# Retimed slot tables for the interleaved layer-norm, gate and query/key steps of the ViT tower, with one added TensorE wait

A Trainium2 kernel in raw Bass, reviewed for correctness before it was run.

## The reference

~~~python
import numpy as np
import jax
import jax.numpy as jnp
def _softmax(x, axis=-1):
    return jax.nn.softmax(x, axis=axis)
def _gelu(x):
    return jax.nn.gelu(x, approximate=True)
def _silu(x):
    return jax.nn.silu(x)
def _sigmoid(x):
    return jax.nn.sigmoid(x)
def _layernorm(x, axis=-1, eps=1e-05):
    m = jnp.mean(x, axis=axis, keepdims=True)
    v = jnp.var(x, axis=axis, keepdims=True)
    return (x - m) / jnp.sqrt(v + eps)
def _scatter_add(tgt, idx, src, axis=0):
    return tgt.at[idx].add(src)
def _segment_sum(src, seg, n):
    return jax.ops.segment_sum(src, seg, n)
kernel_name = 'mk_vit_tower_cls_d1_tok_img512_r4_04ffef'
def setup_inputs(seed: int=0):
    np.random.seed(seed)
    _w = jnp.asarray
    def _rec_inputs():
        import jax
        import jax.numpy as jnp
        _rk = jax.random.key(seed)
        x = -0.000190493 + 0.999948 * jax.random.normal(jax.random.fold_in(_rk, 1), (64, 2, 104, 104), jnp.float32)
        cls_tok = 0.02 * jax.random.normal(jax.random.fold_in(_rk, 5), (1, 1, 128), jnp.float32)
        return (x, cls_tok)
    x, cls_tok = _rec_inputs()
    def _L0_tok_setup():
        import jax, jax.numpy as jnp
        import numpy as np
        HP = 4
        PATCH = 8
        EPS = 1e-07
        def _shifts(x):
            h, w = (x.shape[2], x.shape[3])
            pad2 = ((0, 0), (0, 0))
            left_up = jnp.pad(x[:, :, HP:, :w - HP], pad2 + ((0, HP), (HP, 0)))
            right_up = jnp.pad(x[:, :, HP:, HP:], pad2 + ((0, HP), (0, HP)))
            left_down = jnp.pad(x[:, :, :h - HP, :w - HP], pad2 + ((HP, 0), (HP, 0)))
            right_down = jnp.pad(x[:, :, :h - HP, HP:], pad2 + ((HP, 0), (0, HP)))
            return (left_up, right_up, left_down, right_down)
        key = jax.random.key(seed)
        k1, k2, k3, k4 = jax.random.split(key, 4)
        B, C, S = (128, 2, 104)
        embed_dim = 128
        x = jax.random.normal(k1, (B, C, S, S), dtype=jnp.float32)
        gamma = 1.0 + 0.05 * jax.random.normal(k2, (10, S, S), dtype=jnp.float32)
        beta = 0.05 * jax.random.normal(k3, (10, S, S), dtype=jnp.float32)
        W = 0.02 * jax.random.normal(k4, (embed_dim, 10, PATCH, PATCH), dtype=jnp.float32)
        b = jnp.zeros((embed_dim,), dtype=jnp.float32)
        return {'x': x, 'gamma': gamma, 'beta': beta, 'W': W, 'b': b}
    _L0_tok_all = _L0_tok_setup()
    _L0_tok_in = {k: v for k, v in _L0_tok_all.items() if k in ('gamma', 'beta', 'W', 'b')}
    del _L0_tok_all
    def _L0_attn_setup():
        import jax, jax.numpy as jnp
        import numpy as np
        def _gcn_norm(edge_index, n_nodes):
            loops = jnp.arange(n_nodes, dtype=edge_index.dtype)
            src = jnp.concatenate([edge_index[0], loops])
            dst = jnp.concatenate([edge_index[1], loops])
            deg = jnp.zeros((n_nodes,), jnp.float32).at[dst].add(1.0)
            dinv = jnp.where(deg > 0, jax.lax.rsqrt(deg), 0.0)
            norm = dinv[src] * dinv[dst]
            return (src, dst, norm)
        def _gcn_conv(h, W, b, src, dst, norm):
            m = h.shape[0]
            hw = h @ W
            msgs = hw[:, src, :] * norm[None, :, None]
            agg = jnp.zeros((m, h.shape[1], W.shape[1]), hw.dtype).at[:, dst, :].add(msgs)
            return agg + b
        key = jax.random.key(seed)
        ks = jax.random.split(key, 12)
        B, T, N, E, C = (32, 128, 128, 1024, 4)
        pred_len, n_marks = (64, 4)
        return {'x_enc': jax.random.normal(ks[0], (B, T, N), jnp.float32), 'x_mark_enc': jax.random.normal(ks[1], (B, T, n_marks), jnp.float32), 'x_dec': jax.random.normal(ks[2], (B, pred_len, N), jnp.float32), 'x_mark_dec': jax.random.normal(ks[3], (B, pred_len, n_marks), jnp.float32), 'edge_index': jax.random.randint(ks[4], (2, E), 0, N, jnp.int64 if jax.config.jax_enable_x64 else jnp.int32), 'W1': jax.random.normal(ks[5], (1, C), jnp.float32) * 0.1, 'b1': jax.random.normal(ks[6], (C,), jnp.float32) * 0.1, 'W2': jax.random.normal(ks[7], (C, C), jnp.float32) * 0.1, 'b2': jax.random.normal(ks[8], (C,), jnp.float32) * 0.1, 'Wp': jax.random.normal(ks[9], (N, N * (1 + C)), jnp.float32) * 0.02, 'bp': jax.random.normal(ks[10], (N,), jnp.float32) * 0.02}
    _L0_attn_all = _L0_attn_setup()
    _L0_attn_in = {k: v for k, v in _L0_attn_all.items() if k in ('x_mark_enc', 'x_dec', 'x_mark_dec', 'edge_index', 'W1', 'b1', 'W2', 'b2', 'Wp', 'bp')}
    del _L0_attn_all
    def _L0_ffn_setup():
        import jax, jax.numpy as jnp
        import numpy as np
        B, N, DIM = (1, 512, 128)
        DH, H = (64, 8)
        E, FF = (8, 512)
        def _layernorm(x, g, b, eps=1e-05):
            mu = jnp.mean(x, axis=-1, keepdims=True)
            var = jnp.mean(jnp.square(x - mu), axis=-1, keepdims=True)
            return (x - mu) * jax.lax.rsqrt(var + eps) * g + b
        def _l2norm(x, eps=1e-12):
            return x / jnp.sqrt(jnp.sum(jnp.square(x), axis=-1, keepdims=True) + eps)
        key = jax.random.key(seed)
        ks = jax.random.split(key, 12)
        g = lambda k, shape: jax.random.normal(k, shape, jnp.float32) * 0.02
        return {'x': jax.random.normal(ks[0], (B, N, DIM), jnp.float32), 'ln_g': jnp.ones((DIM,), jnp.float32), 'ln_b': jnp.zeros((DIM,), jnp.float32), 'Wq': g(ks[1], (DIM, DIM)), 'Wk': g(ks[2], (DIM, DIM)), 'Wv': g(ks[3], (DIM, DIM)), 'Wo': g(ks[4], (DIM, DIM)), 'qn_g': jnp.ones((DH,), jnp.float32), 'kn_g': jnp.ones((DH,), jnp.float32), 'gate_W': g(ks[5], (DIM, E)), 'gate_b': jnp.zeros((E,), jnp.float32), 'W1': g(ks[6], (E, DIM, FF)), 'b1': jnp.zeros((E, FF), jnp.float32), 'W2': g(ks[7], (E, FF, DIM)), 'b2': jnp.zeros((E, DIM), jnp.float32)}
    _L0_ffn_all = _L0_ffn_setup()
    _L0_ffn_in = {k: v for k, v in _L0_ffn_all.items() if k in ('ln_g', 'ln_b', 'Wq', 'Wk', 'Wv', 'Wo', 'qn_g', 'kn_g', 'gate_W', 'gate_b', 'W1', 'b1', 'W2', 'b2')}
    del _L0_ffn_all
    return {'x': x, 'cls_tok': cls_tok, 'L0_tok_gamma': _L0_tok_in['gamma'], 'L0_tok_beta': _L0_tok_in['beta'], 'L0_tok_W': _L0_tok_in['W'], 'L0_tok_b': _L0_tok_in['b'], 'L0_attn_x_mark_enc': _L0_attn_in['x_mark_enc'], 'L0_attn_x_dec': _L0_attn_in['x_dec'], 'L0_attn_x_mark_dec': _L0_attn_in['x_mark_dec'], 'L0_attn_edge_index': _L0_attn_in['edge_index'], 'L0_attn_W1': _L0_attn_in['W1'], 'L0_attn_b1': _L0_attn_in['b1'], 'L0_attn_W2': _L0_attn_in['W2'], 'L0_attn_b2': _L0_attn_in['b2'], 'L0_attn_Wp': _L0_attn_in['Wp'], 'L0_attn_bp': _L0_attn_in['bp'], 'L0_ffn_ln_g': _L0_ffn_in['ln_g'], 'L0_ffn_ln_b': _L0_ffn_in['ln_b'], 'L0_ffn_Wq': _L0_ffn_in['Wq'], 'L0_ffn_Wk': _L0_ffn_in['Wk'], 'L0_ffn_Wv': _L0_ffn_in['Wv'], 'L0_ffn_Wo': _L0_ffn_in['Wo'], 'L0_ffn_qn_g': _L0_ffn_in['qn_g'], 'L0_ffn_kn_g': _L0_ffn_in['kn_g'], 'L0_ffn_gate_W': _L0_ffn_in['gate_W'], 'L0_ffn_gate_b': _L0_ffn_in['gate_b'], 'L0_ffn_W1': _L0_ffn_in['W1'], 'L0_ffn_b1': _L0_ffn_in['b1'], 'L0_ffn_W2': _L0_ffn_in['W2'], 'L0_ffn_b2': _L0_ffn_in['b2']}
def reference(x, cls_tok, L0_tok_gamma, L0_tok_beta, L0_tok_W, L0_tok_b, L0_attn_x_mark_enc, L0_attn_x_dec, L0_attn_x_mark_dec, L0_attn_edge_index, L0_attn_W1, L0_attn_b1, L0_attn_W2, L0_attn_b2, L0_attn_Wp, L0_attn_bp, L0_ffn_ln_g, L0_ffn_ln_b, L0_ffn_Wq, L0_ffn_Wk, L0_ffn_Wv, L0_ffn_Wo, L0_ffn_qn_g, L0_ffn_kn_g, L0_ffn_gate_W, L0_ffn_gate_b, L0_ffn_W1, L0_ffn_b1, L0_ffn_W2, L0_ffn_b2):
    import jax
    import jax.numpy as jnp
    def _L0_tok_ref(x, gamma, beta, W, b):
        import jax, jax.numpy as jnp
        import numpy as np
        HP = 4
        PATCH = 8
        EPS = 1e-07
        def _shifts(x):
            h, w = (x.shape[2], x.shape[3])
            pad2 = ((0, 0), (0, 0))
            left_up = jnp.pad(x[:, :, HP:, :w - HP], pad2 + ((0, HP), (HP, 0)))
            right_up = jnp.pad(x[:, :, HP:, HP:], pad2 + ((0, HP), (0, HP)))
            left_down = jnp.pad(x[:, :, :h - HP, :w - HP], pad2 + ((HP, 0), (HP, 0)))
            right_down = jnp.pad(x[:, :, :h - HP, HP:], pad2 + ((HP, 0), (0, HP)))
            return (left_up, right_up, left_down, right_down)
        lu, ru, ld, rd = _shifts(x)
        concat = jnp.concatenate((x, lu, ru, ld, rd), axis=1)
        mean = jnp.mean(concat, axis=(1, 2, 3), keepdims=True)
        var = jnp.var(concat, axis=(1, 2, 3), keepdims=True)
        normed = (concat - mean) * jax.lax.rsqrt(var + EPS)
        normed = normed * gamma[None] + beta[None]
        y = jax.lax.conv_general_dilated(normed, W, window_strides=(PATCH, PATCH), padding='VALID', dimension_numbers=('NCHW', 'OIHW', 'NCHW'))
        y = y + b[None, :, None, None]
        B, E = (y.shape[0], y.shape[1])
        y = y.reshape(B, E, -1).transpose(0, 2, 1)
        return y
    def _L0_attn_ref(x_enc, x_mark_enc, x_dec, x_mark_dec, edge_index, W1, b1, W2, b2, Wp, bp):
        import jax, jax.numpy as jnp
        import numpy as np
        def _gcn_norm(edge_index, n_nodes):
            loops = jnp.arange(n_nodes, dtype=edge_index.dtype)
            src = jnp.concatenate([edge_index[0], loops])
            dst = jnp.concatenate([edge_index[1], loops])
            deg = jnp.zeros((n_nodes,), jnp.float32).at[dst].add(1.0)
            dinv = jnp.where(deg > 0, jax.lax.rsqrt(deg), 0.0)
            norm = dinv[src] * dinv[dst]
            return (src, dst, norm)
        def _gcn_conv(h, W, b, src, dst, norm):
            m = h.shape[0]
            hw = h @ W
            msgs = hw[:, src, :] * norm[None, :, None]
            agg = jnp.zeros((m, h.shape[1], W.shape[1]), hw.dtype).at[:, dst, :].add(msgs)
            return agg + b
        B, T, N = x_enc.shape
        src, dst, norm = _gcn_norm(edge_index, N)
        x = x_enc.reshape(B * T, N, 1)
        h = jax.nn.relu(_gcn_conv(x, W1, b1, src, dst, norm))
        h = _gcn_conv(h, W2, b2, src, dst, norm)
        gcn_output = h.reshape(B, T, N, -1)
        x_combined = jnp.concatenate([x_enc[..., None], gcn_output], axis=-1)
        x_combined = x_combined.reshape(B, T, -1)
        x_projected = x_combined @ Wp.T + bp
        return x_projected
    def _L0_ffn_ref(x, ln_g, ln_b, Wq, Wk, Wv, Wo, qn_g, kn_g, gate_W, gate_b, W1, b1, W2, b2):
        import jax, jax.numpy as jnp
        import numpy as np
        B, N, DIM = (1, 512, 128)
        DH, H = (64, 8)
        E, FF = (8, 512)
        def _layernorm(x, g, b, eps=1e-05):
            mu = jnp.mean(x, axis=-1, keepdims=True)
            var = jnp.mean(jnp.square(x - mu), axis=-1, keepdims=True)
            return (x - mu) * jax.lax.rsqrt(var + eps) * g + b
        def _l2norm(x, eps=1e-12):
            return x / jnp.sqrt(jnp.sum(jnp.square(x), axis=-1, keepdims=True) + eps)
        b, n, d = x.shape
        dh = qn_g.shape[0]
        h = d // dh
        hx = _layernorm(x, ln_g, ln_b)
        q = (hx @ Wq).reshape(b, n, h, dh).transpose(0, 2, 1, 3)
        k = (hx @ Wk).reshape(b, n, h, dh).transpose(0, 2, 1, 3)
        v = (hx @ Wv).reshape(b, n, h, dh).transpose(0, 2, 1, 3)
        scale = jnp.sqrt(jnp.float32(dh))
        q = _l2norm(q) * scale * qn_g
        k = _l2norm(k) * scale * kn_g
        scores = jnp.einsum('bhqd,bhkd->bhqk', q, k) * dh ** (-0.5)
        causal = jnp.tril(jnp.ones((n, n), bool))
        scores = jnp.where(causal, scores, jnp.finfo(scores.dtype).min)
        attn = jax.nn.softmax(scores, axis=-1)
        o = jnp.einsum('bhqk,bhkd->bhqd', attn, v)
        y = o.transpose(0, 2, 1, 3).reshape(b, n, d) @ Wo
        gate = jax.nn.softmax(y @ gate_W + gate_b, axis=-1)
        hid = jax.nn.gelu(jnp.einsum('bnd,edf->bnef', y, W1) + b1)
        eo = jnp.einsum('bnef,efd->bned', hid, W2) + b2
        out = jnp.einsum('bned,bne->bnd', eo, gate)
        return out
    h = _L0_tok_ref(x, L0_tok_gamma, L0_tok_beta, L0_tok_W, L0_tok_b)
    h = jnp.concatenate([jnp.broadcast_to(cls_tok, (h.shape[0], 1, h.shape[2])), h], axis=1)
    h = h + _L0_attn_ref(_layernorm(h, axis=-1), L0_attn_x_mark_enc, L0_attn_x_dec, L0_attn_x_mark_dec, L0_attn_edge_index, L0_attn_W1, L0_attn_b1, L0_attn_W2, L0_attn_b2, L0_attn_Wp, L0_attn_bp)
    h = h + _L0_ffn_ref(_layernorm(h, axis=-1), L0_ffn_ln_g, L0_ffn_ln_b, L0_ffn_Wq, L0_ffn_Wk, L0_ffn_Wv, L0_ffn_Wo, L0_ffn_qn_g, L0_ffn_kn_g, L0_ffn_gate_W, L0_ffn_gate_b, L0_ffn_W1, L0_ffn_b1, L0_ffn_W2, L0_ffn_b2)
    return h
_drawn_inputs = setup_inputs
def setup_inputs(seed=0):
    import zlib
    import numpy as np
    out = dict(_drawn_inputs(seed))
    spreads = {'L0_tok_b': (0.0, 0.1),
     'L0_ffn_ln_g': (1.0, 0.6),
     'L0_ffn_ln_b': (0.0, 0.8),
     'L0_ffn_qn_g': (1.0, 0.6),
     'L0_ffn_kn_g': (1.0, 0.6),
     'L0_ffn_gate_b': (0.0, 0.8),
     'L0_ffn_b1': (0.0, 0.603),
     'L0_ffn_b2': (0.0, 0.69)}
    factors = {'L0_attn_W1': 8.0,
     'L0_attn_b1': 8.0,
     'L0_attn_W2': 6.28,
     'L0_ffn_Wq': 8.0,
     'L0_ffn_Wk': 8.0,
     'L0_ffn_Wv': 8.0,
     'L0_ffn_Wo': 8.0,
     'L0_ffn_gate_W': 8.0,
     'L0_ffn_W1': 8.0,
     'L0_ffn_W2': 3.954}
    for name, (base, spread) in spreads.items():
        noise = np.random.default_rng([zlib.crc32(name.encode()), seed]).standard_normal(out[name].shape)
        drawn = base * np.exp(spread * noise) if base else spread * noise
        out[name] = jnp.asarray(drawn.astype(out[name].dtype))
    for name, factor in factors.items():
        out[name] = (out[name] * factor).astype(out[name].dtype)
    return out
~~~

## The kernel before

This version passed the check below.

Parts that the change does not touch are left out, as marked.

~~~python
from contextlib import ExitStack
import concourse.bass as bass
from concourse import mybir
F32 = mybir.dt.float32
F16 = mybir.dt.float16
I32 = mybir.dt.int32
ALU = mybir.AluOpType
ACT = mybir.ActivationFunctionType
AX = mybir.AxisListType
B, C, S = 64, 2, 104
HP, PATCH = 4, 8
NP = S // PATCH
FRAME = S + 2 * HP
NG1 = FRAME // PATCH
SHIFTS = 5
D = 128
TOK = NP * NP + 1
NB = 4
G = B // NB
T = NB * TOK
TH = T // 2
QC = TOK // 2
TILES = T // QC
H, DH = 2, 64
E, FF = 8, 512
CH = FF // D
SLOTS = E * CH
LAG = 3
NHID, NPART = 3, 4
EPS_TOK, EPS_LN, EPS_L2 = 1e-7, 1e-5, 1e-12
EDGES = 1024
EK = EDGES // 128
NST = 4
AREA = 22444
LN2_SLOTS = {"row2": 0, "cast2": 2, "hx": 0}
GATE_SLOTS = {"turn": 1, "turned": 0, "bias": 5, "init": 3}
QK_SLOTS = {"q": 7, "k": 9, "sums": 13, "root0": 11, "root1": 12, "root2": 13, "krow": 17, "kcast": 19, "kn": 17}
EARLY_SLOTS = {"fix0": 4, "fix1": 5, "fix2": 6, "fix3": 7, "mean": 11, "dev": 9, "sq": 12, "var": 15,
               "root0": 14, "root1": 15, "root2": 16, "row": 21, "cast": 23, "xn": 21, "edges": 26,
               "relu0": 26, "relu1": 27, "relu2": 28, "relu3": 29}
RSQRT_SEED = 0x5F3759DF
W_ROW = 6
MASKED = -1e30
COUNT = C * SHIFTS * S * S
KP = C * PATCH * PATCH
CELLS = NG1 * NG1
R1, R0 = 4, 3
COL_B1, COL_TB, COL_BP, COL_LNG, COL_LNB, COL_CLS, COL_QN, COL_KN = 0, 32, 33, 34, 35, 36, 37, 38
PACK_A = {"gamma": SHIFTS * NP * NP, "conv_w": SHIFTS * D}
PACK_B = {"beta": SHIFTS * NP * NP, "cols": 39, "scal": 28, "wp": 5 * D, "wv_t": D, "wo": D, "wq": D,
          "wk": D, "gate_w": E, "gate_b": E, "b2": D}
def vit_tower(nc, cells1, cells0, pack_a, pack_b, edge, w1, w2, out):
    with ExitStack() as ctx:
        def sb(name, shape, dt=F32):
            return ctx.enter_context(nc.sbuf_tensor(name, shape, dt))
        def sem(name):
            return ctx.enter_context(nc.semaphore(name))
        bank = [ctx.enter_context(nc.psum_tensor(f"pair{i}", [128, 2, 512], F32)) for i in range(4)]
        hid_ps = bank[0:2]
        eo_ps = bank[2]
        fr_ps = bank[3]
        def flat(pair):
            return pair[:, :, :].rearrange("p b n -> p (b n)")
        def halves(ps):
            return ps[:, :, 0:TH]
        def two(ap):
            return ap.rearrange("p (b n) -> p b n", b=2)
        ht = sb("ht", [128, B * TOK])
        ws = sb("ws", [128, 4 * SLOTS * D // 2])
        w1h, w1l, w2h, w2l = (ws[:, i * SLOTS * D // 2:(i + 1) * SLOTS * D // 2].bitcast(F16) for i in range(4))
        packs = {}
        for name, layout in (("pack_a", PACK_A), ("pack_b", PACK_B)):
            whole = sb(name + "_sb", [128, sum(layout.values())])
            packs[name] = whole
            o = 0
            for part, n in layout.items():
                packs[part] = whole[:, o:o + n]
                o += n
        gam, conv_w, beta, cols, scal = (packs[n] for n in ("gamma", "conv_w", "beta", "cols", "scal"))
        wp_t, wv_t, wo_s, wq_s, wk_s = (packs[n] for n in ("wp", "wv_t", "wo", "wq", "wk"))
        gate_ws, gate_bs, b2_s = packs["gate_w"], packs["gate_b"][0:QC, :], packs["b2"][0:E, :]
        area = sb("area", [128, AREA])
        stage_all = sb("stage_sb", [128, NST * FF])
        stage = [stage_all[:, i * FF:(i + 1) * FF] for i in range(NST)]
        ident = sb("ident", [128, 128])
        ident16 = sb("ident16", [128, 128], F16)
        mean_m = sb("mean_m", [128, 128])
        count_m = sb("count_m", [128, 128])
        ones_r = sb("ones_r", [1, 128])
        head_m = sb("head_m", [128, 128])
# ... lines 91 to 107 left out
        ROOTS = {"qk": slice(0, 4 * TILES), "ln1": slice(4 * TILES, 5 * TILES), "ln2": slice(5 * TILES, 6 * TILES)}
# ... lines 109 to 120 left out
        gate_dram = nc.dram_tensor("gate_scratch", (E, T), F32, kind="Internal").ap()
# ... lines 122 to 137 left out
        at[0] = 0
        dev, sq, h1 = take(T), take(T), take(4 * T)
        sqk, fix = h1[:, 0:T], h1[:, T:T + NB * NP * NP]
        xh, qs, kb, sqq = (take(T) for _ in range(4))
# ... lines 142 to 170 left out
        mean2_ps, dev2_ready, sq2_ready, var2_ps = map(sem, ("mean2_ps", "dev2_ready", "sq2_ready", "var2_ps"))
        hx_ready = sem("hx_ready")
        q_ps, q_ready, k_ps, k_ready = map(sem, ("q_ps", "q_ready", "k_ps", "k_ready"))
        ss_ready, ss_ps, kn_ready = map(sem, ("ss_ready", "ss_ps", "kn_ready"))
# ... lines 175 to 184 left out
        PREP_PE, PREP_ACT, PREP_DVE = 8, 9, 22
# ... lines 186 to 189 left out
        SCORE = H * 3 * QC
# ... lines 191 to 206 left out
        def _(sp):
# ... lines 208 to 229 left out
            for p in range(NP):
                load1(p + 1)
                load0(p)
                for i in weights_at(p):
                    load_weights(i)
            def gates(g, later=True):
                sp.wait_ge(gt_ready, g + 1)
                sp.dma_start(gate_dram, gt_t[:, :]).then_inc(gate_out, 16)
# ... lines 238 to 244 left out
            def store(g):
                sp.wait_ge(acc_step, E * (g + 1))
                sp.dma_start(out[:, bass.ds(g * T, T)], acc).then_inc(out_done, 16)
            gates(0, later=False)
            with sp.Fori(1, G) as g:
                store(g - 1)
                gates(g)
            store(G - 1)
            sp.wait_ge(out_done, 16 * G)
# ... lines 254 to 327 left out
        def _(act):
            act.dma_start(edge_i[:, :], edge).then_inc(edge_in, 16)
            act.dma_start(packs["pack_b"][:, :], pack_b).then_inc(pack_b_in, 16)
            def prep_evac(p):
                if p == 2:
                    act.wait_ge(pe_prep, 1)
                    nc.scalar.activation(conv_u[:, :], hid_ps[0][:, 0, 0:NP * NP], ACT.Copy).then_inc(act_prep, 1)
                    nc.scalar.activation(conv_b[:, :], hid_ps[0][:, 1, 0:NP * NP], ACT.Identity,
                                         bias=col(COL_TB)).then_inc(act_prep, 1)
                    act.wait_ge(dve_prep, 1)
                    nc.scalar.activation(deg[:, 1:2], deg[:, 0:1], ACT.Sqrt).then_inc(act_prep, 1)
# ... lines 339 to 341 left out
                if p == 5:
                    act.wait_ge(pe_prep, 6)
                    nc.scalar.activation(gcn_c[:, :], hid_ps[0][:, 0, 128:129], ACT.Identity,
                                         bias=col(COL_BP)).then_inc(act_prep, 1)
                    nc.scalar.activation(wvo[:, 0:D], hid_ps[0][:, 1, 0:D], ACT.Copy).then_inc(act_prep, 1)
                    nc.scalar.activation(wvo[:, D:2 * D], hid_ps[1][:, 1, 0:D], ACT.Copy).then_inc(act_prep, 1)
# ... lines 348 to 386 left out
            act.wait_ge(stat_step, 14)
            nc.scalar.activation(stat[:, 5 * B:6 * B], stat[:, 4 * B:5 * B], ACT.Sqrt, bias=eps[:, 0:1]).then_inc(act_stat, 1)
            def var_evac(g, kind, ready, n, scale, at):
                act.wait_ge(ready, g + 1)
                nc.scalar.activation(root_in[:, ROOTS[kind]], fr_ps[0:QC, 0, 0:n], ACT.Identity,
                                     bias=eps[0:QC, at:at + 1], scale=scale).then_inc(var_out[kind], 1)
            def row_evac(g, kind, rows):
                act.wait_ge(row_ps[kind], g + 1)
                nc.scalar.activation(two(fac[0:rows, :]), halves(fr_ps)[0:rows], ACT.Copy).then_inc(row_out[kind], 1)
            def early(g, step):
                if step == "sq":
                    act.wait_ge(dev_ready, g + 1)
                    nc.scalar.activation(sq, dev, ACT.Square).then_inc(sq_ready, 1)
                if step == "var":
                    var_evac(g, "ln1", var_ps, TILES, 1.0, 1)
                if step == "row":
                    row_evac(g, "ln1", 1)
                if step[:4] == "relu":
                    c = int(step[4])
                    act.wait_ge(g_ps, g + 1)
                    nc.scalar.activation(two(h1[:, c * T:(c + 1) * T]), halves(fr_ps), ACT.Relu,
                                         bias=scal[:, 4 + c:5 + c], scale=scal[:, c:c + 1]).then_inc(h1_ready, 1)
            def graph(g, step):
                if step == "sq2":
                    act.wait_ge(dev2_ready, g + 1)
                    nc.scalar.activation(sq, dev, ACT.Square).then_inc(sq2_ready, 1)
                if step == "var2":
                    var_evac(g, "ln2", var2_ps, TILES, 1.0 + EPS_LN, 2)
                if step == "row2":
                    row_evac(g, "ln2", 1)
            def queries_keys(g, step):
                if step == "q":
                    act.wait_ge(q_ps, g + 1)
                    nc.scalar.activation(two(sqq), halves(fr_ps), ACT.Square, bias=att_b[:, 0:1]).then_inc(ss_ready, 1)
                    nc.scalar.activation(two(qs), halves(fr_ps), ACT.Identity, bias=att_b[:, 3:4],
                                         scale=gq[:, 1:2]).then_inc(q_ready, 1)
                if step == "k":
                    act.wait_ge(k_ps, g + 1)
                    nc.scalar.activation(two(sqk), halves(fr_ps), ACT.Square, bias=att_b[:, 1:2]).then_inc(ss_ready, 1)
                    nc.scalar.activation(two(kb), halves(fr_ps), ACT.Identity, bias=att_b[:, 1:2]).then_inc(k_ready, 1)
                if step == "sums":
                    var_evac(g, "qk", ss_ps, 4 * TILES, 1.0, 3)
                if step == "krow":
                    row_evac(g, "qk", H)
            def values_evac(g, b, later):
# ... lines 432 to 436 left out
            def exps(g, b):
                act.wait_ge(nb_ready, g * (NB // 2) + b // 2 + 1)
                for c in range(2):
                    for h in range(H):
                        n = 4 * b + 2 * c + h
                        o0, w = score_at(h, c)
                        nc.scalar.activation(probs[:, b * SCORE + o0:b * SCORE + o0 + w],
                                             score_ps_at(b)[:, h, c * QC:c * QC + w], ACT.Exp,
                                             bias=nbias[:, n:n + 1], scale=rq[:, n:n + 1],
                                             accum_out=sm[:, n:n + 1]).then_inc(exp_ready, 1)
            def attention(g, later, ahead):
# ... lines 448 to 454 left out
                act.wait_ge(pv_ps, NB * (g + 1))
                nc.scalar.activation(two(y32), halves(hid_ps[0]), ACT.Identity, bias=att_b[:, 2:3]).then_inc(y_ready, 1)
                act.wait_ge(lg_step, 3 * (g + 1))
                nc.scalar.activation(lge[:, :], lg[:, :], ACT.Exp).then_inc(lge_ready, 1)
            def experts(g, slot):
# ... lines 460 to 463 left out
                nc.scalar.activation(two(hid[slot % NHID]), halves(hid_ps[slot % 2]), ACT.Gelu_apprx_tanh,
                                     bias=col(COL_B1 + slot)).then_inc(hid_ready, 1)
                if slot % 2:
                    if slot >= NPART:
                        act.wait_ge(chunk_used, n - NPART + 1)
                    nc.scalar.activation(two(hh[slot % NPART]), halves(hid_ps[slot % 2]), ACT.Gelu_apprx_tanh,
                                         bias=col(COL_B1 + slot)).then_inc(hhi_act, 1)
            def ffn(g, ahead):
                for slot in range(SLOTS):
                    experts(g, slot)
                    for step in steps_in(LN2_SLOTS, slot):
                        graph(g + 1, step)
                    for step in steps_in(QK_SLOTS, slot):
                        queries_keys(g + 1, step)
                    if ahead:
                        for step in steps_in(EARLY_SLOTS, slot):
                            early(g + 2, step)
            for step in EARLY_SLOTS:
                early(0, step)
            for step in ("sq2", "var2", "row2"):
                graph(0, step)
            for slot in range(SLOTS):
                for step in steps_in(QK_SLOTS, slot):
                    queries_keys(0, step)
                for step in steps_in(EARLY_SLOTS, slot):
                    early(1, step)
            attention(0, False, True)
            with act.Fori(1, G - 1) as g:
                ffn(g - 1, True)
                attention(g, True, True)
            ffn(G - 2, False)
            attention(G - 1, True, False)
            for slot in range(SLOTS):
                experts(G - 1, slot)
        @block.tensor
        def _(pe):
            mm, tr = nc.tensor.matmul, nc.tensor.transpose
            pe.wait_ge(pack_a_in, 16)
            def prepare(p):
                if p == 1:
# ... lines 504 to 511 left out
                    for k in range(EK):
                        mm(hid_ps[1][:, 0, 0:D], oh[:, (EK + k) * D:(EK + k + 1) * D], oh[:, k * D:(k + 1) * D],
                           start=(k == 0), stop=False)
                    mm(hid_ps[1][:, 0, 0:D], ident16[:, :], ident16[:, :], start=False, stop=True).then_inc(pe_prep, 1)
                if p == 2:
                    pe.wait_ge(dve_prep, 3)
# ... lines 518 to 558 left out
            def row_of(g, kind, first, rows):
# ... lines 560 to 564 left out
                last.then_inc(row_ps[kind], 1)
            def cast(g, kind, rows):
                pe.wait_ge(row_out[kind], g + 1)
                both(head_sel[:, :] if rows == H else ones_r[:, :], two(fac[0:rows, :])).then_inc(cast_ps[kind], 1)
# ... lines 569 to 573 left out
            def early(g, step, later=True):
                if step == "mean":
                    pe.wait_ge(fixed, NB * (g + 1))
                    if later:
                        pe.wait_ge(k_ready, g)
                    both(mean_m[:, :], tokens(g)).then_inc(mean_ps, 1)
                if step == "var":
                    pe.wait_ge(sq_ready, g + 1)
                    if later:
                        pe.wait_ge(var_out["qk"], g)
                    means(sq).then_inc(var_ps, 1)
                if step == "row":
                    if later:
                        pe.wait_ge(kn_ready, g)
                    row_of(g, "ln1", 4 * TILES, 1)
                if step == "cast":
                    cast(g, "ln1", 1)
                if step == "edges":
                    pe.wait_ge(xn_ready, g + 1)
                    both(adj_t[:, :], two(dev)).then_inc(g_ps, 1)
            def graph(g, step):
                if step == "plain":
                    pe.wait_ge(h1_ready, 4 * (g + 1))
                    both(wp_t[:, 0:D], two(dev), stop=False)
                if step in range(4):
                    last = both(gcn_m[:, step * D:(step + 1) * D], two(h1[:, step * T:(step + 1) * T]),
                                start=False, stop=(step == 3))
                    if step == 3:
                        last.then_inc(gcn_ps, 1)
# ... lines 603 to 605 left out
                if step == "var2":
                    pe.wait_ge(sq2_ready, g + 1)
                    means(sq).then_inc(var2_ps, 1)
                if step == "row2":
                    row_of(g, "ln2", 5 * TILES, 1)
                if step == "cast2":
                    cast(g, "ln2", 1)
            def queries_keys(g, step, later=True, ahead=True):
                if step == "q":
                    pe.wait_ge(hx_ready, g + 1)
                    if later:
                        pe.wait_ge(acc_init, g)
                    both(wq_s, two(xh)).then_inc(q_ps, 1)
                if step == "k":
                    pe.wait_ge(q_ready, g + 1)
                    both(wk_s, two(xh)).then_inc(k_ps, 1)
                if step == "sums":
                    pe.wait_ge(k_ready, g + 1)
                    pe.wait_ge(ss_ready, 2 * (g + 1))
# ... lines 625 to 631 left out
                    last.then_inc(ss_ps, 1)
                if step == "krow":
                    if ahead:
                        pe.wait_ge(var_out["ln1"], g + 2)
                    row_of(g, "qk", 2 * TILES, H)
                if step == "kcast":
                    cast(g, "qk", H)
            def values(g, b, later):
                if b == 0 and later:
                    pe.wait_ge(hid_ready, g * SLOTS - 1)
                if b == 2 and later:
                    pe.wait_ge(hhi_act, g * (SLOTS // 2))
                for k in range(2):
                    t = 2 * b + k
                    last = mm(hid_ps[b // 2][0:QC, b % 2, k * H * D:(k + 1) * H * D], xh[:, t * QC:(t + 1) * QC],
                              wvo[:, :], start=True, stop=True)
                last.then_inc(vp_ps, 1)
            def scores(g, b):
                if b == 0:
                    pe.wait_ge(kn_ready, g + 1)
                pe.wait_ge(vp_ready, g * NB + 2 * (b // 2) + 2)
                ps = score_ps_at(b)
                for h in range(H):
                    p = slice(h * DH, (h + 1) * DH)
                    for c in range(2):
                        w = (c + 1) * QC
                        mm(ps[:, h, c * QC:c * QC + w], qs[p, (2 * b + c) * QC:(2 * b + c + 1) * QC],
                           kb[p, b * TOK:b * TOK + w], start=True, stop=False)
                        last = mm(ps[:, h, c * QC + w - QC:c * QC + w], identb[:, :], mask[:, :], start=False, stop=True)
                last.then_inc(score_ps, 1)
            def turn_probs(g, b, later):
                pe.wait_ge(p_ready, g * NB + b + 1)
                if b >= 2:
                    pe.wait_ge(pt_ready, g * NB + b - 1)
                elif later:
                    pe.wait_ge(tmp_ready, g * E)
                for n in range(3 * H):
                    last = tr(eo_ps[0:QC, b % 2, n * QC:(n + 1) * QC],
                              probs[:, b * SCORE + n * QC:b * SCORE + (n + 1) * QC], ident[0:QC, 0:QC])
                last.then_inc(pt_ps, 1)
            def weigh(g, b):
                pe.wait_ge(pt_ready, g * NB + b + 1)
                for k in range(2):
                    for h in range(H):
                        v0 = b * 512 + k * H * D + h * D
                        p0 = h * 3 * QC + k * TOK
                        y0 = (b % 2) * TOK
                        last = mm(hid_ps[0][:, b // 2, y0 + k * QC:y0 + TOK], vp[:, v0:v0 + D],
                                  pt[b % 2][0:QC, p0:p0 + TOK - k * QC],
                                  start=(k == 0 and h == 0), stop=(k == 1 and h == H - 1))
                last.then_inc(pv_ps, 1)
            def gates(g, step):
                if step == "turn":
                    pe.wait_ge(gate_step, 3 * (g + 1))
                    for t in range(TILES):
                        b, m = t // NB, t % NB
                        last = tr(eo_ps[0:E, b, m * QC:(m + 1) * QC], gts[:, t * E:(t + 1) * E], ident[0:QC, 0:QC])
                    last.then_inc(gt_ps, 1)
                if step == "bias":
                    pe.wait_ge(gt_ready, g + 1)
                    both(b2_s, two(gt_t[:, :])).then_inc(b2_ps, 1)
            def attention(g, later, ahead):
                def graph_of(*steps):
                    if ahead:
                        for step in steps:
                            graph(g + 1, step)
                for b in range(LAG if later else 0, NB):
                    values(g, b, later)
                scores(g, 0)
                scores(g, 1)
                graph_of("plain", 0)
                scores(g, 2)
                scores(g, 3)
                graph_of(1, 2)
                turn_probs(g, 0, later)
                turn_probs(g, 1, later)
                graph_of(3)
                weigh(g, 0)
                weigh(g, 1)
                graph_of("mean2")
                turn_probs(g, 2, later)
                turn_probs(g, 3, later)
                graph_of("var2")
                weigh(g, 2)
                weigh(g, 3)
                pe.wait_ge(y_ready, g + 1)
                pe.wait_ge(pt_ready, NB * (g + 1))
                for t in range(TILES):
                    last = mm(eo_ps[0:QC, 0, t * E:(t + 1) * E], y32[:, t * QC:(t + 1) * QC], gate_ws,
                              start=True, stop=True)
                last.then_inc(logit_ps, 1)
            def experts_in(g, slot):
                n = g * SLOTS + slot
                if slot == 0:
                    pe.wait_ge(yl_ready, g + 1)
                elif slot >= 2 and slot % 2 == 0:
                    pe.wait_ge(hid_ready, n - 1)
                elif slot >= 2:
                    pe.wait_ge(hhi_act, g * (SLOTS // 2) + (slot - 1) // 2)
                w = slice(slot * D, (slot + 1) * D)
                for i, (lhs, rhs) in enumerate(((w1h, yh), (w1h, yl), (w1l, yh))):
                    for j in range(2):
                        last = mm(hid_ps[slot % 2][:, j, 0:TH], lhs[:, w], rhs[:, j * TH:(j + 1) * TH],
                                  start=(i == 0), stop=(i == 2))
                last.then_inc(hid_ps_ready, 1)
            def experts_out(g, m):
                n = g * SLOTS + m
                pe.wait_ge(hlo_ready, n + 1)
                if m == 0:
                    pe.wait_ge(gt_ready, g + 1)
                if m and m % CH == 0:
                    pe.wait_ge(tmp_ready, g * E + m // CH)
                w = slice(m * D, (m + 1) * D)
                for i, (lhs, rhs) in enumerate(((w2h, hh[m % NPART]), (w2h, hl[m % NPART]), (w2l, hh[m % NPART]))):
                    for j in range(2):
                        last = mm(eo_ps[:, j, 0:TH], lhs[:, w], rhs[:, j * TH:(j + 1) * TH],
                                  start=(m % CH == 0 and i == 0), stop=(m % CH == CH - 1 and i == 2))
                last.then_inc(chunk_used, 1)
            def ffn(g, ahead):
                for slot in range(SLOTS + LAG):
                    if slot < SLOTS:
                        experts_in(g, slot)
                        for step in steps_in(LN2_SLOTS, slot):
                            graph(g + 1, step)
                        for step in steps_in(GATE_SLOTS, slot):
                            gates(g, step)
                        for step in steps_in(QK_SLOTS, slot):
                            queries_keys(g + 1, step, ahead=ahead)
                        if ahead:
                            for step in steps_in(EARLY_SLOTS, slot):
                                early(g + 2, step)
                    else:
                        values(g + 1, slot - SLOTS, True)
                    if slot >= LAG:
                        experts_out(g, slot - LAG)
            for step in EARLY_SLOTS:
                early(0, step, later=False)
            for step in ("plain", 0, 1, 2, 3, "mean2", "var2", "row2", "cast2"):
                graph(0, step)
            for slot in range(SLOTS):
                for step in steps_in(QK_SLOTS, slot):
                    queries_keys(0, step, later=False)
                for step in steps_in(EARLY_SLOTS, slot):
                    early(1, step)
            attention(0, False, True)
            pe.wait_ge(wlo_done, 2 * E)
            with pe.Fori(1, G - 1) as g:
                ffn(g - 1, True)
                attention(g, True, True)
            ffn(G - 2, False)
            attention(G - 1, True, False)
            for slot in range(SLOTS + LAG):
                if slot < SLOTS:
                    experts_in(G - 1, slot)
                    for step in steps_in(GATE_SLOTS, slot):
                        gates(G - 1, step)
                if slot >= LAG:
                    experts_out(G - 1, slot - LAG)
        @block.vector
        def _(dve):
            v = nc.vector
            def prepare(p):
                if p == 0:
                    dve.wait_ge(consts_ready, 1)
                    dve.wait_ge(edge_in, 16)
                    v.tensor_copy(edge_f[:, :], edge_i[:, :]).then_inc(oh_step, 1)
                    dve.wait_ge(oh_step, 1)
                    for k in range(2 * EK):
                        v.tensor_scalar(oh[:, k * D:(k + 1) * D], iota_f, edge_f[:, k:k + 1], None,
                                        ALU.is_equal).then_inc(oh_step, 1)
                if p == 2:
                    dve.wait_ge(pe_prep, 2)
                    v.tensor_reduce(deg[:, 0:1], hid_ps[1][:, 0, 0:D], AX.X, ALU.add).then_inc(dve_prep, 1)
                    dve.wait_ge(act_prep, 3)
                    v.reciprocal(deg[:, 2:3], deg[:, 1:2]).then_inc(dve_prep, 1)
                    dve.wait_ge(dve_prep, 2)
                    v.tensor_scalar(adj_n, hid_ps[1][:, 0, 0:D], deg[:, 2:3], None, ALU.mult).then_inc(dve_prep, 1)
                if p == 3:
                    dve.wait_ge(pe_prep, 3)
                    v.tensor_scalar(adj_t[:, :], hid_ps[1][:, 1, 0:D], deg[:, 2:3], None, ALU.mult).then_inc(dve_prep, 1)
                if p == 5:
                    dve.wait_ge(pe_prep, 5)
                    for k in range(4):
                        src = hid_ps[1][:, 0, k * D:(k + 1) * D]
                        for c in range(4):
                            dst, w = gcn_m[:, c * D:(c + 1) * D], scal[:, 8 + 4 * c + k:9 + 4 * c + k]
                            if k == 0:
                                v.tensor_scalar(dst, src, w, None, ALU.mult).then_inc(dve_prep, 1)
                            else:
                                dve.wait_ge(dve_prep, 4 + 4 * (k - 1) + c + 1)
                                v.scalar_tensor_tensor(dst, src, w, dst, ALU.mult, ALU.add).then_inc(dve_prep, 1)
                    v.tensor_scalar(gq[:, 0:1], col(COL_QN), float(DH) ** 0.5, None, ALU.mult).then_inc(dve_prep, 1)
                    dve.wait_ge(dve_prep, 21)
                    v.tensor_tensor(gq[:, 1:2], gq[:, 0:1], col(COL_KN), ALU.mult).then_inc(dve_prep, 1)
            dve.wait_ge(pack_a_in, 16)
            gam_v = gam.rearrange("p (s i j) -> p s i j", s=SHIFTS, i=NP)
            def square_sum(a):
                dve.wait_ge(xsq_done, order1(a) + 1)
                if a == 0:
                    v.tensor_scalar(as1, sq1[0], 0.5, None, ALU.mult).then_inc(sqsum1_done, 1)
                else:
                    dve.wait_ge(sqsum1_done, a)
                    v.scalar_tensor_tensor(as1, sq1[a % 2], 0.5 if a == NP else 1.0, as1,
                                           ALU.mult, ALU.add).then_inc(sqsum1_done, 1)
            for p in range(NP):
                if p == 0:
# ... lines 838 to 898 left out
            def early(g, step):
                if step[:3] == "fix":
# ... lines 901 to 905 left out
                    v.scalar_tensor_tensor(h_b, h_b, img[:, bass.ds(g * NB + b, 1)], fix_b,
                                           ALU.mult, ALU.add).then_inc(fixed, 1)
                if step == "dev":
                    dve.wait_ge(mean_ps, g + 1)
                    v.tensor_tensor(two(dev), tokens(g), halves(fr_ps), ALU.subtract).then_inc(dev_ready, 1)
                if step[:4] == "root":
                    roots(g, "ln1", int(step[4]))
                if step == "xn":
                    dve.wait_ge(cast_ps["ln1"], g + 1)
                    v.tensor_tensor(two(dev), two(dev), halves(fr_ps), ALU.mult).then_inc(xn_ready, 1)
            def graph(g, step):
                if step == "h2":
# ... lines 918 to 920 left out
                if step == "dev2":
                    dve.wait_ge(mean2_ps, g + 1)
                    dve.wait_ge(h2_ready, g + 1)
                    v.tensor_tensor(two(dev), tokens(g), halves(fr_ps), ALU.subtract).then_inc(dev2_ready, 1)
                if step == "roots2":
                    for n in range(3):
                        roots(g, "ln2", n)
                if step == "hx":
                    dve.wait_ge(cast_ps["ln2"], g + 1)
                    v.scalar_tensor_tensor(two(xh), two(dev), col(COL_LNG), halves(fr_ps),
                                           ALU.mult, ALU.mult).then_inc(hx_ready, 1)
            def queries_keys(g, step):
                if step[:4] == "root":
                    roots(g, "qk", int(step[4]))
                if step == "kn":
                    dve.wait_ge(cast_ps["qk"], g + 1)
                    v.tensor_tensor(two(kb), two(kb), halves(fr_ps), ALU.mult).then_inc(kn_ready, 1)
# ... lines 938 to 947 left out
            def normalise(g, b):
# ... lines 949 to 957 left out
                last.then_inc(p_ready, 1)
            def turned(g, b):
                dve.wait_ge(pt_ps, g * NB + b + 1)
                if b >= 2:
                    dve.wait_ge(pv_ps, g * NB + b - 1)
                v.tensor_copy(pt[b % 2][0:QC, :], eo_ps[0:QC, b % 2, 0:SCORE]).then_inc(pt_ready, 1)
            def attention(g, later, ahead):
# ... lines 965 to 967 left out
                normalise(g, 1)
                turned(g, 0)
                turned(g, 1)
                if ahead:
                    graph(g + 1, "h2")
                normalise(g, 2)
                normalise(g, 3)
                if ahead:
                    graph(g + 1, "dev2")
                turned(g, 2)
                turned(g, 3)
                dve.wait_ge(y_ready, g + 1)
                v.tensor_copy(yh, y32).then_inc(yh_ready, 1)
# ... lines 981 to 999 left out
                v.tensor_tensor(gts[:, :].rearrange("p (t e) -> p t e", e=E), lge3,
                                gm[:, 0:TILES].unsqueeze(2).broadcast_to([QC, TILES, E]),
                                ALU.mult).then_inc(gate_step, 1)
            def gates(g, step, later):
                if step == "turned":
                    dve.wait_ge(gt_ps, g + 1)
                    if later:
                        dve.wait_ge(gate_out, 16 * g)
                    v.tensor_copy(two(gt_t[:, :]), halves(eo_ps)[0:E]).then_inc(gt_ready, 1)
                if step == "init":
                    dve.wait_ge(b2_ps, g + 1)
                    if later:
# ... lines 1012 to 1031 left out
            def expert_slot(g, slot):
                if slot < SLOTS:
                    experts(g, slot)
                if slot >= LAG and (slot - LAG) % CH == CH - 1:
                    weigh(g, (slot - LAG) // CH)
            def ffn(g, successor=True, ahead=True, later=True):
                for slot in range(SLOTS + LAG):
                    expert_slot(g, slot)
                    for step in steps_in(GATE_SLOTS, slot):
                        gates(g, step, later)
                    if successor:
                        for step in steps_in(LN2_SLOTS, slot):
                            graph(g + 1, step)
                        for step in steps_in(QK_SLOTS, slot):
                            queries_keys(g + 1, step)
                    if ahead:
                        for step in steps_in(EARLY_SLOTS, slot):
                            early(g + 2, step)
            for step in EARLY_SLOTS:
                early(0, step)
            for step in ("h2", "dev2", "roots2", "hx"):
                graph(0, step)
            for slot in range(SLOTS):
                for step in steps_in(QK_SLOTS, slot):
                    queries_keys(0, step)
                for step in steps_in(EARLY_SLOTS, slot):
                    early(1, step)
            attention(0, False, True)
            ffn(0, later=False)
            attention(1, True, True)
            with dve.Fori(2, G - 1) as g:
                ffn(g - 1)
                attention(g, True, True)
            ffn(G - 2, ahead=False)
            attention(G - 1, True, False)
            ffn(G - 1, successor=False, ahead=False)
def kernel(**inputs):
    import numpy as np
# ... lines 1070 to 1083 left out
    vectors = [a("L0_ffn_b1").reshape(-1, D), a("L0_tok_b"), a("L0_attn_bp"), a("L0_ffn_ln_g"), a("L0_ffn_ln_b"),
               a("cls_tok").reshape(1, D), np.tile(a("L0_ffn_qn_g"), H), np.tile(a("L0_ffn_kn_g"), H)]
# ... lines 1086 to 1089 left out
    pack_b = pack(PACK_B, {
        "beta": patches(a("L0_tok_beta")),
        "cols": np.concatenate([v.reshape(-1, D) for v in vectors]).T,
        "scal": np.tile(np.concatenate(scalars), (128, 1)),
        "wp": a("L0_attn_Wp").reshape(D, D, 5).transpose(1, 2, 0).reshape(D, -1),
        "wv_t": a("L0_ffn_Wv").T, "wo": a("L0_ffn_Wo"), "wq": a("L0_ffn_Wq"), "wk": a("L0_ffn_Wk"),
        "gate_w": a("L0_ffn_gate_W"), "gate_b": np.tile(a("L0_ffn_gate_b"), (128, 1)),
        "b2": np.pad(a("L0_ffn_b2"), ((0, 128 - E), (0, 0)))})
    arrays = {
# ... lines 1099 to 1101 left out
        "w2": np.ascontiguousarray(a("L0_ffn_W2").reshape(SLOTS, D, D).transpose(1, 0, 2).reshape(D, -1))}
    nc = bacc.Bacc("TRN2", target_bir_lowering=False, num_devices=1)
    args = [nc.dram_tensor(n, v.shape, mybir.dt.from_np(v.dtype), kind="ExternalInput").ap() for n, v in arrays.items()]
    args.append(nc.dram_tensor("tower_out", (D, B * TOK), F32, kind="ExternalOutput").ap())
# ... lines 1106 to 1109 left out
~~~

## The change

While one group's experts run, the kernel threads the next groups' layer-norm, query/key and graph work through 32 expert slots. This change moves most VectorE and ScalarE steps to the slot in which TensorE produces their input, or later, so that neither engine stalls early in its queue and delays the expert stream. Because `hx` now runs two slots later, the gate-bias matmul that reuses the same PSUM pair waits explicitly for `hx_ready`. The last group has no successor and skips that wait.

~~~diff
--- before.py
+++ after.py
@@ -31,14 +31,14 @@
 EDGES = 1024
 EK = EDGES // 128
 NST = 4
 AREA = 22444
-LN2_SLOTS = {"row2": 0, "cast2": 2, "hx": 0}
-GATE_SLOTS = {"turn": 1, "turned": 0, "bias": 5, "init": 3}
-QK_SLOTS = {"q": 7, "k": 9, "sums": 13, "root0": 11, "root1": 12, "root2": 13, "krow": 17, "kcast": 19, "kn": 17}
-EARLY_SLOTS = {"fix0": 4, "fix1": 5, "fix2": 6, "fix3": 7, "mean": 11, "dev": 9, "sq": 12, "var": 15,
-               "root0": 14, "root1": 15, "root2": 16, "row": 21, "cast": 23, "xn": 21, "edges": 26,
-               "relu0": 26, "relu1": 27, "relu2": 28, "relu3": 29}
+LN2_SLOTS = {"row2": 0, "cast2": 2, "hx": 2}
+GATE_SLOTS = {"turn": 1, "turned": 0, "bias": 5, "init": 5}
+QK_SLOTS = {"q": 7, "k": 9, "sums": 14, "root0": 14, "root1": 15, "root2": 16, "krow": 19, "kcast": 21, "kn": 21}
+EARLY_SLOTS = {"fix0": 3, "fix1": 4, "fix2": 6, "fix3": 7, "mean": 11, "dev": 11, "sq": 12, "var": 16,
+               "root0": 17, "root1": 18, "root2": 19, "row": 24, "cast": 26, "xn": 26, "edges": 29,
+               "relu0": 29, "relu1": 30, "relu2": 31, "relu3": 31}
 RSQRT_SEED = 0x5F3759DF
 W_ROW = 6
 MASKED = -1e30
 COUNT = C * SHIFTS * S * S
@@ -679,17 +679,19 @@
                         last = mm(hid_ps[0][:, b // 2, y0 + k * QC:y0 + TOK], vp[:, v0:v0 + D],
                                   pt[b % 2][0:QC, p0:p0 + TOK - k * QC],
                                   start=(k == 0 and h == 0), stop=(k == 1 and h == H - 1))
                 last.then_inc(pv_ps, 1)
-            def gates(g, step):
+            def gates(g, step, successor=True):
                 if step == "turn":
                     pe.wait_ge(gate_step, 3 * (g + 1))
                     for t in range(TILES):
                         b, m = t // NB, t % NB
                         last = tr(eo_ps[0:E, b, m * QC:(m + 1) * QC], gts[:, t * E:(t + 1) * E], ident[0:QC, 0:QC])
                     last.then_inc(gt_ps, 1)
                 if step == "bias":
                     pe.wait_ge(gt_ready, g + 1)
+                    if successor:
+                        pe.wait_ge(hx_ready, g + 2)
                     both(b2_s, two(gt_t[:, :])).then_inc(b2_ps, 1)
             def attention(g, later, ahead):
                 def graph_of(*steps):
                     if ahead:
@@ -783,9 +785,9 @@
             for slot in range(SLOTS + LAG):
                 if slot < SLOTS:
                     experts_in(G - 1, slot)
                     for step in steps_in(GATE_SLOTS, slot):
-                        gates(G - 1, step)
+                        gates(G - 1, step, successor=False)
                 if slot >= LAG:
                     experts_out(G - 1, slot - LAG)
         @block.vector
         def _(dve):
~~~

## The check

The check is the build for the chip, then a run in the instruction-level simulator with its race detector on. The run must end, and the outputs must be finite and agree with the reference within bounds. The ways it can end:

A. it passes
B. a data race: two accesses to the same memory (SBUF, PSUM or DRAM) that nothing orders, a PSUM bank conflict among them
C. a semaphore race: a wait that different increments can meet, or an increment or clear that is not ordered with a wait and can change what the wait sees
D. deadlock or hang: instructions wait on each other for ever, whether the build finds the cycle, the simulator stops, or the run times out
E. NaN or inf turns up in an output or on the way
F. wrong values: finite, but they differ from the reference by more than the check allows
G. a read of memory that was never written or still holds another tile's data, or an access out of bounds
H. the build refuses the kernel: no space, an operand or instruction that the hardware rules do not allow, or a check of the builder such as low-precision accumulation
I. the chip stops the program with an error

## The review, before the run

The main hazard is `fr_ps`, one PSUM pair shared by most side steps. Moving a reader later is safe only if the next TensorE writer waits for that reader by semaphore and not by slot distance.

TensorE's new order on `fr_ps` is row2 0, cast2 2, bias 5, q 7, k 9, mean 11, sums 14, var 16, krow 19, kcast 21, row 24, cast 26, edges 29. The relative order is unchanged. Each hand-over:

- row2 to cast2: `pe.wait_ge(row_out[kind], g + 1)`.
- cast2 to bias: the reader is `hx`. Formerly `hx` sat in VectorE slot 0, and the slot-4 `experts_out` wait on `hlo_ready` for slot 1 covered it. At slot 2 that cover is gone, and `gt_ready` does not help because `turned` precedes `hx`. The new `pe.wait_ge(hx_ready, g + 2)` closes it. The prologue gives 1 and `ffn(g)` runs `graph(g + 1, "hx")`, which gives g+2, so the value is exact. `ffn(G - 2)` waits for G, which is reached. The last group passes `successor=False`; its previous `fr_ps` reader is `kn`, covered by `kn_ready` in `scores`.
- bias to q: `acc_init`, still after `init`.
- q to k: `q_ready`. k to mean: `k_ready`.
- mean to sums: the wait is in omitted lines. In the prologue no expert traffic could order `dev` before `sums`, so the passing version must have had an explicit wait there.
- sums to var: `var_out["qk"]`. var to krow: `var_out["ln1"]`, argument g+1, so g+3, matching `early(g + 2)`.
- krow to kcast: `row_out`. kcast to row: `kn_ready`. row to cast: `row_out`. cast to edges: `xn_ready`. edges to plain: `h1_ready` at 4 per group.

Deadlock: `experts_in` at slot s needs ScalarE slot s-2, and `experts_out` at slot s needs VectorE slot s-3. A side step therefore must not wait on something TensorE reaches too late. The chain is:

- hx 2 after cast2 2; init 5 after bias 5; q 7 after init 5.
- mean 11 after fix3 7 and k 9; dev 11; sq 12; sums 14.
- qk roots 14–16; var 16; ln1 roots 17–19.
- krow 19 after root2 16; kn 21 after kcast 21.
- row 24 after ln1 root2 19 and kn 21; xn 26 after cast 26; edges 29; relu 29–31.

Every edge in this chain points to the same slot or an earlier one. Same-slot pairs do not close a cycle: `weigh` in VectorE slots 14 and 26 waits for `experts_out` in the same TensorE slot, and the TensorE steps before it (sums, cast) wait only on earlier VectorE slots (11, 19, 21).

Accumulator: `init` at 5 still precedes the first `weigh` at slot 6 in VectorE's stream.

Buffers:
- `dev`: read by `hx` at 2, rewritten at 11, normalised at 26 and read by edges at 29.
- `xh`: its previous readers (`values`) finish in attention, before `hx`.
- `fix` lies in `h1[:, T:...]`. Moving fix0 to 3 is safe because `dev2` waited for `mean2_ps`, which TensorE issues after its `h1` reads.
- `sqk` lies in `h1[:, 0:T]`. It is read by sums at 14 and overwritten by relu0 only after `g_ps`.
- `fac`: each row evacuation waits for a `row_ps` issued after the previous cast.
- Root slices: qk roots still precede ln1 roots, so a shared step counter would also keep its order.

The prologue uses the same tables without experts; the same chain resolves in order. With `ahead=False` the early steps vanish on all engines together. Arithmetic, shapes and dtypes are untouched, and the added wait follows existing register-expression waits.

The least-trusted place is `fr_ps` between `dev` and `sums`, because that wait is in omitted lines. Any hidden aliasing in `area` is second.

Chances: A 88%, B 6%, C 1%, D 3%, E 0.5%, F 1%, G 0.2%, H 0.2%, I 0.1%.

Forecast: A

## The result

The version passed the check.

## An earlier try

An earlier version of this change failed with a data race:

~~~text
PsumBankConflict: PSUM bank conflict (core 0): PE WRITE(pair3) and the earlier DVE READ(pair3) both use PSUM bank 6, partitions 0-31, and nothing orders them: the earlier instruction is DVE instruction #252 and engine PE is only synchronized with DVE instructions through #249. Two engines may not access one 2048-byte PSUM bank within the same 32-partition quadrant at the same time, reads included and whether or not their bytes overlap (here partitions 0-127 on DVE and 0-127 on PE): the bank is one single-ported RAM per partition and the hardware does not arbitrate. On trn2 the NEFF runs to completion and NRT reports TRAINIUM_NC_ERROR_TYPE_PSUM_COLLISION (NRT_EXEC_COMPLETED_WITH_ERR, code 1004), a colliding read can return corrupted data and a colliding Activation or DVE write is mostly dropped; measured for every pairing of a PE write, an Activation read or write and a DVE read or write in one block, clean across quadrants and across banks. Order the two with a semaphore wait, or put them on different banks. (neuron-cc's scheduler fences such pairs, in a pass concourse does not run; Tile serializes the accesses to each PSUM bank.)
[cut]
~~~

From that version to this one:

~~~diff
--- before.py
+++ after.py
@@ -674,27 +674,29 @@
                 for k in range(2):
                     for h in range(H):
                         v0 = b * 512 + k * H * D + h * D
                         p0 = h * 3 * QC + k * TOK
                         y0 = (b % 2) * TOK
                         last = mm(hid_ps[0][:, b // 2, y0 + k * QC:y0 + TOK], vp[:, v0:v0 + D],
                                   pt[b % 2][0:QC, p0:p0 + TOK - k * QC],
                                   start=(k == 0 and h == 0), stop=(k == 1 and h == H - 1))
                 last.then_inc(pv_ps, 1)
-            def gates(g, step):
+            def gates(g, step, successor=True):
                 if step == "turn":
                     pe.wait_ge(gate_step, 3 * (g + 1))
                     for t in range(TILES):
                         b, m = t // NB, t % NB
                         last = tr(eo_ps[0:E, b, m * QC:(m + 1) * QC], gts[:, t * E:(t + 1) * E], ident[0:QC, 0:QC])
                     last.then_inc(gt_ps, 1)
                 if step == "bias":
                     pe.wait_ge(gt_ready, g + 1)
+                    if successor:
+                        pe.wait_ge(hx_ready, g + 2)
                     both(b2_s, two(gt_t[:, :])).then_inc(b2_ps, 1)
             def attention(g, later, ahead):
                 def graph_of(*steps):
                     if ahead:
                         for step in steps:
                             graph(g + 1, step)
                 for b in range(LAG if later else 0, NB):
                     values(g, b, later)
                 scores(g, 0)
@@ -778,19 +780,19 @@
             with pe.Fori(1, G - 1) as g:
                 ffn(g - 1, True)
                 attention(g, True, True)
             ffn(G - 2, False)
             attention(G - 1, True, False)
             for slot in range(SLOTS + LAG):
                 if slot < SLOTS:
                     experts_in(G - 1, slot)
                     for step in steps_in(GATE_SLOTS, slot):
-                        gates(G - 1, step)
+                        gates(G - 1, step, successor=False)
                 if slot >= LAG:
                     experts_out(G - 1, slot - LAG)
         @block.vector
         def _(dve):
             v = nc.vector
             def prepare(p):
                 if p == 0:
                     dve.wait_ge(consts_ready, 1)
                     dve.wait_ge(edge_in, 16)
~~~

## Which parts matter

Each of these was run through the same check:

- the change without its part at lines 35 to 40 (from `LN2_SLOTS = {"row2": 0, "cast2": 2, "hx": 0}`) of the kernel before: passed the check
- the change without its part at lines 692 to 692 (from `both(b2_s, two(gt_t[:, :])).then_inc(b2_ps, 1)`) of the kernel before: failed with a data race ("PsumBankConflict: PSUM bank conflict (core 0): PE WRITE(pair3) and the earlier DVE READ(pair3) both use PSUM bank 6, partitions 0-31, and nothing orders them: the earlier instruction is DVE instruction #252 and engine PE is only synchronized with DVE instructions through #249. Two engines may not access one 2048-byte PSUM bank within the same 32-partition quadrant at the same time, reads included and whether or not their bytes overlap (here partitions 0-127 on DVE and 0-127 on PE): the bank is one single-ported RAM per partition and the hardware does not")

## Why

**Bias matmul on `fr_ps` (pair 3): the deciding place.** VectorE's `hx` reads this pair through `halves(fr_ps)`. The next TensorE writer is `both(b2_s, two(gt_t[:, :]))` in slot 5.

With the old tables `hx` sat in VectorE slot 0. TensorE's slot-4 `experts_out` runs with m = 1 and has `pe.wait_ge(hlo_ready, n + 1)`, which reaches past slot 1's expert work on VectorE and so past `hx`.

With `"hx": 2` that cover is gone. In slot 5 the gate step comes before that slot's `experts_out`, so TensorE has seen only slot 1's VectorE work. `pe.wait_ge(gt_ready, g + 1)` does not help, because `turned` sits in slot 0.

The added `pe.wait_ge(hx_ready, g + 2)` supplies the order, and three runs decide the point:
- New tables without the wait failed with `PsumBankConflict`, PE write against DVE read on pair3. PE was "only synchronized with DVE instructions through #249" while the read was #252.
- The wait with the old tables passed.
- Both together passed.

The report does not name `hx`. That follows from the wait on `hx_ready` having removed the conflict.

**The wait's value.** The prologue's `graph(0, "hx")` brings `hx_ready` to 1, and `ffn(g)` runs `graph(g + 1, "hx")`, which brings it to g + 2. Waiting for g + 1 would already be met by the previous group and would order nothing new, so the conflict should return (not run).

**The last group.** `hx` runs once for each group, so the count ends at G. The final loop calls `gates(G - 1, step, successor=False)`. Without that argument TensorE would wait for G + 1 and never go on (not run). The skipped wait is not needed there: the pair's previous reader is `kn`, and `scores` has `pe.wait_ge(kn_ready, g + 1)`.

**No cycle from the new wait.** In TensorE order, `cast2` in slot 2 comes before the bias matmul in slot 5. VectorE's `hx` needs only that cast and earlier work, so TensorE waits on something already fed.

**Other hand-overs of `fr_ps`.** Most carry waits that do not depend on slot numbers:
- `acc_init` before `q`, `q_ready` before `k`, and `k_ready` before `mean`.
- `var_out["qk"]` before `var`, and `var_out["ln1"]` at g + 2 before `krow`.
- `kn_ready` before `row`, `xn_ready` before `edges`, and `h1_ready` before `plain`.

Moving a reader to a later slot leaves those orders intact.

**Accumulator.** `init` in slot 5 still comes before the first `weigh`. That falls in slot 6, since `LAG` is 3 and `CH` is 4.

**Not settled.** The reader `dev` in slot 11 against the writer `sums` in slot 14 needs an order that the printed lines do not show; `k_ready` and `ss_ready` both come from ScalarE steps before it. The pass shows no conflict was reported there, but not which line prevents it. No timing is shown, so whether the retiming saves anything is open.

## On a chip

The pass does not show the kernel's time on a chip, which is the purpose of the new slots; nothing shown measures it. Accuracy of the Gelu, Exp and Sqrt steps on silicon is also open: the Trainium skill's page "ScalarE: Activation LUTs" says these functions are table approximations that are not fp32-exact, and no chip run is shown.

## The review in hindsight

The forecast was right, and the step that decided it was the bias hand-over: "At slot 2 that cover is gone, and `gt_ready` does not help because `turned` precedes `hx`." The earlier try, with the same tables and no added wait, failed on exactly that pair. The review then checked the wait's value over the prologue, the loop and the last group, which is what turns the presence of a wait into an argument that it works.

It also put its least trust in the `dev` to `sums` hand-over. It argued from the prologue, where no expert traffic could order the two, that an explicit wait must exist in the omitted lines. The passing run agrees with that argument but does not print the line. No real flaw shows in the review.

## What to carry to other kernels

When a step that reads a shared PSUM pair moves later in its engine's stream, find the next writer of that pair and name the wait that orders the two. A wait on unrelated work may have covered the old position by accident and stop one or two slots short of the new one. Check the new wait's value against the increments of the prologue, the loop and the last trip. The Trainium skill's page "PSUM — Partial Sum Buffer" says the hardware does not arbitrate such accesses, so slot distance alone is no protection.
